# Rescheduling the ternary-weight setup across GpSimd and TensorE, with fewer waits around it

A Trainium2 kernel in raw Bass, reviewed for correctness before it was run.

## The reference

~~~python
import numpy as np
import jax
import jax.numpy as jnp
def _softmax(x, axis=-1):
    return jax.nn.softmax(x, axis=axis)
def _gelu(x):
    return jax.nn.gelu(x, approximate=True)
def _silu(x):
    return jax.nn.silu(x)
def _sigmoid(x):
    return jax.nn.sigmoid(x)
def _layernorm(x, axis=-1, eps=1e-05):
    m = jnp.mean(x, axis=axis, keepdims=True)
    v = jnp.var(x, axis=axis, keepdims=True)
    return (x - m) / jnp.sqrt(v + eps)
def _scatter_add(tgt, idx, src, axis=0):
    return tgt.at[idx].add(src)
def _segment_sum(src, seg, n):
    return jax.ops.segment_sum(src, seg, n)
kernel_name = 'mk_seq_postln_d1_jaxref_r2_a62a91'
def setup_inputs(seed: int=0):
    np.random.seed(seed)
    _w = jnp.asarray
    def _L0_attn_setup():
        import jax, jax.numpy as jnp
        import numpy as np
        B, L, H, P = (4, 2048, 512, 128)
        def _bin_op(ei, ej):
            A_i, Bu_i = ei
            A_j, Bu_j = ej
            return (A_j * A_i, A_j * Bu_i + Bu_j)
        def _s5(x, log_real, imag, B_real, B_imag, C_real, C_imag, D, log_Delta):
            Lam = jax.lax.complex(-jnp.exp(log_real), imag)
            B_tilde = jax.lax.complex(B_real, B_imag)
            C_tilde = jax.lax.complex(C_real, C_imag)
            Delta = jnp.exp(log_Delta)
            Lambda_bar = jnp.exp(Lam * Delta)
            Lam_safe = jnp.where(jnp.abs(Lam) < 1e-06, jnp.full_like(Lam, 1e-06), Lam)
            B_bar = ((Lambda_bar - 1.0) / Lam_safe)[:, None] * B_tilde
            Bu = x.astype(jnp.complex64) @ B_bar.T
            La = jnp.broadcast_to(Lambda_bar[None, None, :], Bu.shape)
            _, xs = jax.lax.associative_scan(_bin_op, (La, Bu), axis=1)
            ys = jnp.real(xs @ C_tilde.T) + D * x
            return jax.nn.gelu(ys, approximate=False)
        key = jax.random.key(seed)
        ks = jax.random.split(key, 17)
        std_b = 1.0 / H ** 0.5
        std_c = 1.0 / P ** 0.5
        d = {'x': jax.random.normal(ks[0], (B, L, H), dtype=jnp.float32)}
        for i, pfx in enumerate(['fwd', 'bwd']):
            o = 1 + 8 * i
            d[pfx + '_log_real'] = jax.random.normal(ks[o], (P,)) * 0.5
            d[pfx + '_imag'] = jax.random.normal(ks[o + 1], (P,))
            d[pfx + '_B_real'] = jax.random.normal(ks[o + 2], (P, H)) * std_b
            d[pfx + '_B_imag'] = jax.random.normal(ks[o + 3], (P, H)) * std_b
            d[pfx + '_C_real'] = jax.random.normal(ks[o + 4], (H, P)) * std_c
            d[pfx + '_C_imag'] = jax.random.normal(ks[o + 5], (H, P)) * std_c
            d[pfx + '_D'] = jnp.ones((H,), dtype=jnp.float32)
            d[pfx + '_log_Delta'] = jnp.zeros((P,), dtype=jnp.float32)
        return d
    _L0_attn_in = _L0_attn_setup()
    def _L0_ffn_setup():
        import jax, jax.numpy as jnp
        import numpy as np
        EPS = 1e-05
        @jax.custom_vjp
        def ste_quantize(w):
            scale = jnp.maximum(jnp.mean(jnp.abs(w)), EPS)
            return jnp.clip(jnp.round(w / scale), -1.0, 1.0)
        def _ste_fwd(w):
            return (ste_quantize(w), None)
        def _ste_bwd(_, g):
            return (g,)
        ste_quantize.defvjp(_ste_fwd, _ste_bwd)
        key = jax.random.key(seed)
        k1, k2 = jax.random.split(key)
        x = jax.random.normal(k1, (8, 4096, 512), dtype=jnp.float32)
        weight = jax.random.normal(k2, (512, 512), dtype=jnp.float32) * 0.02
        return {'x': x, 'weight': weight}
    _L0_ffn_in = _L0_ffn_setup()
    _d = {'L0_attn_x': _L0_attn_in['x'], 'L0_attn_fwd_log_real': _L0_attn_in['fwd_log_real'], 'L0_attn_fwd_imag': _L0_attn_in['fwd_imag'], 'L0_attn_fwd_B_real': _L0_attn_in['fwd_B_real'], 'L0_attn_fwd_B_imag': _L0_attn_in['fwd_B_imag'], 'L0_attn_fwd_C_real': _L0_attn_in['fwd_C_real'], 'L0_attn_fwd_C_imag': _L0_attn_in['fwd_C_imag'], 'L0_attn_fwd_D': _L0_attn_in['fwd_D'], 'L0_attn_fwd_log_Delta': _L0_attn_in['fwd_log_Delta'], 'L0_attn_bwd_log_real': _L0_attn_in['bwd_log_real'], 'L0_attn_bwd_imag': _L0_attn_in['bwd_imag'], 'L0_attn_bwd_B_real': _L0_attn_in['bwd_B_real'], 'L0_attn_bwd_B_imag': _L0_attn_in['bwd_B_imag'], 'L0_attn_bwd_C_real': _L0_attn_in['bwd_C_real'], 'L0_attn_bwd_C_imag': _L0_attn_in['bwd_C_imag'], 'L0_attn_bwd_D': _L0_attn_in['bwd_D'], 'L0_attn_bwd_log_Delta': _L0_attn_in['bwd_log_Delta'], 'L0_ffn_weight': _L0_ffn_in['weight']}
    _x0 = _d['L0_attn_x']
    _d['L0_attn_x'] = jax.random.normal(jax.random.fold_in(jax.random.key(seed), 1), (4, 2048, 512), dtype=_x0.dtype)
    del _x0
    return _d
def reference(L0_attn_x, L0_attn_fwd_log_real, L0_attn_fwd_imag, L0_attn_fwd_B_real, L0_attn_fwd_B_imag, L0_attn_fwd_C_real, L0_attn_fwd_C_imag, L0_attn_fwd_D, L0_attn_fwd_log_Delta, L0_attn_bwd_log_real, L0_attn_bwd_imag, L0_attn_bwd_B_real, L0_attn_bwd_B_imag, L0_attn_bwd_C_real, L0_attn_bwd_C_imag, L0_attn_bwd_D, L0_attn_bwd_log_Delta, L0_ffn_weight):
    def _L0_attn_ref(x, fwd_log_real, fwd_imag, fwd_B_real, fwd_B_imag, fwd_C_real, fwd_C_imag, fwd_D, fwd_log_Delta, bwd_log_real, bwd_imag, bwd_B_real, bwd_B_imag, bwd_C_real, bwd_C_imag, bwd_D, bwd_log_Delta):
        import jax, jax.numpy as jnp
        import numpy as np
        B, L, H, P = (4, 2048, 512, 128)
        def _bin_op(ei, ej):
            A_i, Bu_i = ei
            A_j, Bu_j = ej
            return (A_j * A_i, A_j * Bu_i + Bu_j)
        def _s5(x, log_real, imag, B_real, B_imag, C_real, C_imag, D, log_Delta):
            Lam = jax.lax.complex(-jnp.exp(log_real), imag)
            B_tilde = jax.lax.complex(B_real, B_imag)
            C_tilde = jax.lax.complex(C_real, C_imag)
            Delta = jnp.exp(log_Delta)
            Lambda_bar = jnp.exp(Lam * Delta)
            Lam_safe = jnp.where(jnp.abs(Lam) < 1e-06, jnp.full_like(Lam, 1e-06), Lam)
            B_bar = ((Lambda_bar - 1.0) / Lam_safe)[:, None] * B_tilde
            Bu = x.astype(jnp.complex64) @ B_bar.T
            La = jnp.broadcast_to(Lambda_bar[None, None, :], Bu.shape)
            _, xs = jax.lax.associative_scan(_bin_op, (La, Bu), axis=1)
            ys = jnp.real(xs @ C_tilde.T) + D * x
            return jax.nn.gelu(ys, approximate=False)
        y_f = _s5(x, fwd_log_real, fwd_imag, fwd_B_real, fwd_B_imag, fwd_C_real, fwd_C_imag, fwd_D, fwd_log_Delta)
        x_flip = jnp.flip(x, axis=1)
        y_b = _s5(x_flip, bwd_log_real, bwd_imag, bwd_B_real, bwd_B_imag, bwd_C_real, bwd_C_imag, bwd_D, bwd_log_Delta)
        return y_f + jnp.flip(y_b, axis=1)
    def _L0_ffn_ref(x, weight):
        import jax, jax.numpy as jnp
        import numpy as np
        EPS = 1e-05
        @jax.custom_vjp
        def ste_quantize(w):
            scale = jnp.maximum(jnp.mean(jnp.abs(w)), EPS)
            return jnp.clip(jnp.round(w / scale), -1.0, 1.0)
        def _ste_fwd(w):
            return (ste_quantize(w), None)
        def _ste_bwd(_, g):
            return (g,)
        ste_quantize.defvjp(_ste_fwd, _ste_bwd)
        w_ternary = ste_quantize(weight)
        scale = jnp.maximum(jnp.mean(jnp.abs(weight)), EPS)
        return jnp.einsum('bsi,oi->bso', x, w_ternary * scale)
    x = L0_attn_x
    x = _layernorm(x + _L0_attn_ref(x, L0_attn_fwd_log_real, L0_attn_fwd_imag, L0_attn_fwd_B_real, L0_attn_fwd_B_imag, L0_attn_fwd_C_real, L0_attn_fwd_C_imag, L0_attn_fwd_D, L0_attn_fwd_log_Delta, L0_attn_bwd_log_real, L0_attn_bwd_imag, L0_attn_bwd_B_real, L0_attn_bwd_B_imag, L0_attn_bwd_C_real, L0_attn_bwd_C_imag, L0_attn_bwd_D, L0_attn_bwd_log_Delta), axis=-1)
    x = _layernorm(x + _L0_ffn_ref(x, L0_ffn_weight), axis=-1)
    return x
_drawn_inputs = setup_inputs
def setup_inputs(seed=0):
    import zlib
    import numpy as np
    out = dict(_drawn_inputs(seed))
    spreads = {'L0_attn_fwd_D': (1.0, 0.2),
     'L0_attn_fwd_log_Delta': (0.0, 0.1),
     'L0_attn_bwd_D': (1.0, 0.2),
     'L0_attn_bwd_log_Delta': (0.0, 0.1)}
    factors = {}
    for name, (base, spread) in spreads.items():
        noise = np.random.default_rng([zlib.crc32(name.encode()), seed]).standard_normal(out[name].shape)
        drawn = base * np.exp(spread * noise) if base else spread * noise
        out[name] = jnp.asarray(drawn.astype(out[name].dtype))
    for name, factor in factors.items():
        out[name] = (out[name] * factor).astype(out[name].dtype)
    return out
~~~

## The kernel before

This version passed the check below.

Parts that the change does not touch are left out, as marked.

~~~python
import concourse.bass as bass
from concourse import mybir
from contextlib import ExitStack
import numpy as np
P = 128
NB, L, H = 4, 2048, 512
T = 512
NK = L // T
HB = H // P
TB = T // P
EPS = 1e-5
LAM_MIN = 1e-6
MAGIC = 12582912.0
TWO_PI = 2 * np.pi
PI_1 = float(np.float32(6.28125))
PI_2 = float(np.float32(TWO_PI - PI_1))
PI_3 = float(np.float32(TWO_PI - PI_1 - PI_2))
PI_DOWN = float(np.nextafter(np.float32(np.pi), np.float32(0)))
F_, B_ = 0, 1
def build(nc, x_d, bt_d, ct_d, wt_d, d_d, par_d, out_d):
    f32, f32r = mybir.dt.float32, mybir.dt.float32r
    ALU = mybir.AluOpType
    ACT = mybir.ActivationFunctionType
    AX = mybir.AxisListType.X
    ctx = ExitStack()
    with ctx:
        def sb(name, shape, dt=f32):
            return ctx.enter_context(nc.sbuf_tensor(name, [P] + shape, dt))
        def sem(name):
            return ctx.enter_context(nc.semaphore(name))
# ... lines 31 to 65 left out
        ones = sb("ones", [P])
        small = sb("small", [64])
        minus_half = sb("minus_half", [TB])
        rho = sb("rho", [2])
        scale = sb("scale", [1])
        pu = ctx.enter_context(nc.psum_tensor("pu", [P, 2, 2, T], f32))
        py = ctx.enter_context(nc.psum_tensor("py", [P, 4, T], f32))
# ... lines 73 to 81 left out
        phase_ready, sincos_ready = sem("phase_ready"), sem("sincos_ready")
        abs_sums, mean_abs, thresholds = sem("abs_sums"), sem("mean_abs"), sem("thresholds")
        ternary_ready, row_means, wc_ready = sem("ternary_ready"), sem("row_means"), sem("wc_ready")
        means_copied = sem("means_copied")
# ... lines 86 to 141 left out
        bt_raw = s[:, :, :].rearrange("p h (c q) -> p h c q", c=4)
        wt_raw = y[:, 0:HB, :]
        ternary = w[:, :, :]
        phase = y[:, HB:2 * HB, :].rearrange("p (d c) t -> p d c t", d=2)
        means = y[:, HB, :]
        th_hi = sb("th_hi", [2], f32r)
        lam_re, is_small, keep, lam_im = small[:, 22:24], small[:, 24:26], small[:, 26:28], small[:, 28:30]
        modulus, temp = small[:, 30:32], small[:, 32:34]
        lr, li, gain = small[:, 34:36], small[:, 36:38], small[:, 48:52]
        block = ctx.enter_context(nc.Block())
        @block.sync
        def _(sp):
            sp.dma_start(small[:, 0:6], par_d).then_inc(par_loaded, 16)
            sp.dma_start(bt_raw, bt_d).then_inc(bt_loaded, 16)
            def load_a(b, k):
# ... lines 157 to 161 left out
            def step(b, k):
                if first(b) and k == 0:
                    sp.dma_start(wt_raw, wt_d).then_inc(wt_loaded, 16)
                    sp.dma_start(ct[:, :, :], ct_d).then_inc(ct_loaded, 16)
                    sp.dma_start(d_sb[:, :, :], d_d).then_inc(ct_loaded, 16)
# ... lines 167 to 171 left out
                    if last(b):
                        sp.wait_ge(y_read, 2 * HB * (chunk_b(b, k) + 1))
                    sp.wait_ge(s_added, 1 + 2 * HB * chunk_b(b, k) + (HB if last(b) else 2 * HB))
                    sp.dma_start(x_b[:, :, :], x_d[bass.ds(chunk_b(b, k) + 1, 1)]
                                 .rearrange("o p h t -> p (o h) t")).then_inc(xb_loaded, 16)
            steps(sp, step)
            sp.wait_ge(stored, 16 + 16 * (NB * NK + 1))
        @block.tensor
        def _(pe):
            start(pe, y_done, ff_done)
            def u_products(b, k, directions=(F_, B_)):
                for d in directions:
                    if not (first(b) and k == 0):
                        pe.wait_ge(rotated, rotations(b, k) - (k == 0 or d == F_))
                    if first(b) and k == 0 and d == F_:
                        pe.wait_ge(bt_hi_ready, 1)
                    for c in range(2):
                        for h in range(HB):
                            if d == 0 and c == 0:
                                pe.wait_ge(x_hi_ready, HB * chunk_a(b, k) + h + 1)
                            nc.tensor.matmul(pu[:, d, c, :], bt_hi[:, h, 2 * d + c, :], x_hi[:, k % 2, h, :],
                                             start=(h == 0), stop=False)
                    if first(b) and k == 0:
                        pe.wait_ge(bt_lo_ready, d + 1)
                    for c in range(2):
                        for h in range(HB):
                            nc.tensor.matmul(pu[:, d, c, :], bt_lo[:, h, 2 * d + c, :], x_hi[:, k % 2, h, :],
                                             start=False, stop=False)
                    for c in range(2):
                        for h in range(HB):
                            if d == 0 and c == 0:
                                pe.wait_ge(x_lo_ready, HB * chunk_a(b, k) + h + 1)
                            mm = nc.tensor.matmul(pu[:, d, c, :], bt_hi[:, h, 2 * d + c, :], x_lo[:, k % 2, h, :],
                                                  start=False, stop=(h == HB - 1))
                    mm.then_inc(u_done, 1)
            def y_products(b, k, directions=(F_, B_)):
                n = chunk_b(b, k)
                for d in directions:
                    if d == F_:
                        pe.wait_ge(rotated, rotations(b, k) - (0 if last(b) and k else 2))
                    elif k == 0:
                        pe.wait_ge(rotated, rotations(b, 0))
                    if d == B_ and ahead(b, k) and k > 1:
                        pe.wait_ge(y_read, 2 * HB * (n - 1) + HB)
                    for h in range(HB):
                        if d == B_ and ahead(b, k):
                            acc = pu[:, h // 2, h % 2, :]
                        else:
                            acc = py[:, h, :]
                            if d == F_ and h < 2:
                                pe.wait_ge(w_ready, 1 + TB * n - 1 + h)
                            elif d == F_:
                                pe.wait_ge(t_squared, 1 + TB * n - 3 + h)
                            else:
                                pe.wait_ge(y_read, 2 * HB * n + h + 1)
                        for c in range(2):
                            states = (st_f[:, c, :] if d == F_ else
                                      st_b[:, bass.ds(slot(b - 1, k), 1), c, :].rearrange("p o t -> p (o t)"))
                            mm = nc.tensor.matmul(acc, ct[:, 2 * d + c, P * h:P * h + P], states,
                                                  start=(c == 0), stop=(c == 1))
                        mm.then_inc(y_done, 1)
            def feed_forward(b, k):
                n = chunk_b(b, k)
                pe.wait_ge(y_read, 2 * HB * (n + 1))
                pe.wait_ge(s_added, 1 + 2 * HB * (n + 1))
                def transpose(t):
                    if t >= 2:
                        pe.wait_ge(t_squared, 1 + TB * n + t - 1)
                    for h in range(HB):
                        mm = nc.tensor.transpose(py[:, 2 + t % 2, P * h:P * h + P], s[:, h, P * t:P * t + P],
                                                 ident[:, :])
                    mm.then_inc(t_done, 1)
                def high(t):
                    if t >= 2:
                        pe.wait_ge(w_ready, 1 + TB * n + t - 1)
                    for h in range(HB):
                        nc.tensor.matmul(py[:, t % 2, :], s_hi[:, h, P * t:P * t + P], wc[:, h, :],
                                         start=(h == 0), stop=False)
                def low(t):
                    for h in range(HB):
                        if t == 0:
                            pe.wait_ge(s_lo_ready, HB * n + h + 1)
                        mm = nc.tensor.matmul(py[:, t % 2, :], s_lo[:, h, P * t:P * t + P], wc[:, h, :],
                                              start=False, stop=(h == HB - 1))
                    mm.then_inc(ff_done, 1)
                transpose(0)
                pe.wait_ge(s_hi_ready, HB * (n + 1))
                high(0)
                transpose(1)
                high(1)
                low(0)
                low(1)
                for t in range(2, TB):
                    transpose(t)
                    high(t)
                    low(t)
            def mean_setup():
                pe.wait_ge(abs_sums, 1)
                pe.wait_ge(consts_ready, 1)
                nc.tensor.matmul(py[:, 0, 0:1], ones[:, :], small[:, 40:41], start=True, stop=True)\
                  .then_inc(mean_abs, 1)
            def row_means_setup():
                pe.wait_ge(ternary_ready, 1)
                for h in range(HB):
                    mm = nc.tensor.matmul(py[:, 1, :], ones[:, :], ternary[:, h, :],
                                          start=(h == 0), stop=(h == HB - 1))
                mm.then_inc(row_means, 1)
            def step(b, k):
                if first(b):
                    u_products(b, k)
                elif last(b):
                    y_products(b, k, [F_] if ahead(b, k) else [F_, B_])
                    if ahead(b, k + 1):
                        y_products(b, k + 1, [B_])
                elif k < NK - 1:
                    y_products(b, k)
                    u_products(b, k)
                else:
                    u_products(b, k, [F_])
                    y_products(b, k)
                    u_products(b, k, [B_])
                if not first(b):
                    feed_forward(b, k)
                if first(b) and k == 0:
                    mean_setup()
                if first(b) and k == 2:
                    row_means_setup()
                if first(b) and k == 3:
                    pe.wait_ge(wc_ready, HB)
                    pe.wait_ge(ct_ready, 1)
                    pe.wait_ge(ident_ready, 2)
            steps(pe, step)
        @block.scalar
        def _(act):
            start(act, t_squared, stored)
            act.wait_ge(theta_ready, 1)
            nc.scalar.activation(small[:, 60:62], small[:, 56:58], ACT.Sin)
            nc.scalar.activation(small[:, 58:60], small[:, 62:64], ACT.Sin, scale=-1.0).then_inc(first_sincos, 1)
            act.wait_ge(bt_loaded, 16)
            nc.scalar.activation(bt_hi[:, :, :, :], bt_raw, ACT.Copy).then_inc(bt_hi_ready, 1)
            def tables_setup():
                for d in (F_, B_):
                    act.wait_ge(phase_ready, d + 1)
                    nc.scalar.activation(tab_out[:, d, 1, :], phase[:, d, 0, :], ACT.Sin)
                    nc.scalar.activation(tab_out[:, d, 0, :], phase[:, d, 1, :], ACT.Sin, scale=-1.0)\
                      .then_inc(sincos_ready, 1)
                    if d == F_:
                        act.wait_ge(gain_ready, 1)
                    act.wait_ge(sincos_ready, d + 1)
                    nc.scalar.activation(phase[:, d, 0, :], tab_out[:, d, 1, :], ACT.Identity, scale=gain[:, 2 + d:3 + d])
                    nc.scalar.activation(phase[:, d, 1, :], tab_out[:, d, 1, :], ACT.Identity, scale=gain[:, d:d + 1])\
                      .then_inc(table_products, 1)
            def weights_setup():
                act.wait_ge(wt_loaded, 16)
                nc.scalar.activation(ternary, wt_raw, ACT.Abs, accum_out=small[:, 40:41]).then_inc(abs_sums, 1)
                act.wait_ge(ct_loaded, 32)
                for c in (1, 3):
                    neg = nc.scalar.activation(ct[:, c, :], ct[:, c, :], ACT.Copy, scale=-1.0)
                neg.then_inc(ct_ready, 1)
            def x_high(b, k):
                if not (first(b) and k < 2):
                    act.wait_ge(u_done, 2 * (chunk_a(b, k) - 1))
                act.wait_ge(xa_loaded, 16 * (chunk_a(b, k) + 1))
                for h in range(HB):
                    nc.scalar.activation(x_hi[:, k % 2, h, :], x_a[:, h, :], ACT.Copy).then_inc(x_hi_ready, 1)
            def final(b, k):
                n = chunk_b(b, k)
                act.wait_ge(shift_ready, n + 1)
                halves = 2 if last(b) and k == NK - 1 else 1
                rows = TB // halves
                for i in range(halves):
                    ts = range(rows * i, rows * (i + 1))
                    for t in ts:
                        fin = nc.scalar.activation(w[:, t, :], w[:, t, :], ACT.Identity,
                                                   bias=shift[:, t:t + 1], scale=rstd[:, t:t + 1])
                    fin.then_inc(final_ready, 1)
                    act.wait_ge(final_ready, n + 1 + i)
                    act.dma_start(out_d[bass.ds(n, 1), P * ts[0]:P * (ts[-1] + 1), :]
                                  .rearrange("o (t p) h -> p (o t) h", p=P), w[:, ts[0]:ts[-1] + 1, :])\
                       .then_inc(stored, 16)
            x_high(0, 0)
            def step(b, k):
                if first(b) and k == 0:
                    tables_setup()
                if not first(b):
                    n = chunk_b(b, k)
                    def s_high(h):
                        act.wait_ge(s_added, 1 + 2 * HB * n + HB + h + 1)
                        nc.scalar.activation(s_hi[:, h, :], s[:, h, :], ACT.Copy).then_inc(s_hi_ready, 1)
                    def gelu(n, j):
                        act.wait_ge(y_read, 2 * HB * n + j + 1)
                        nc.scalar.activation(y[:, j, :], y[:, j, :], ACT.Gelu).then_inc(gelu_ready, 1)
                    here, early = outputs(b, k)
                    for j in here:
                        if k and j == (6 if last(b) else 0 if k == NK - 1 else 2):
                            final(b, k - 1)
                        gelu(n, j)
                        if j >= HB + 2:
                            s_high(j - HB - 2)
                    s_high(HB - 2)
                    s_high(HB - 1)
                if not last(b):
                    x_high(*following(b, k))
                if first(b) and k == 0:
                    weights_setup()
                if first(b) and k == NK - 1:
                    act.wait_ge(row_means, 1)
                    nc.scalar.activation(means, py[:, 1, :], ACT.Copy).then_inc(means_copied, 1)
                if not first(b):
                    for t in range(TB):
                        act.wait_ge(t_done, TB * n + t + 1)
                        act.wait_ge(w_ready, 1 + TB * n + max(t - 1, 0))
                        bank = py[:, 2 + t % 2, :]
                        nc.scalar.activation(s_t[:, t % 2, :], bank, ACT.Copy,
                                             accum_out=sums[:, 0, t:t + 1]).then_inc(t_copied, 1)
                        act.wait_ge(t_copied, TB * n + t + 1)
                        nc.scalar.activation(bank, bank, ACT.Square,
                                             accum_out=sums[:, 1, t:t + 1]).then_inc(t_squared, 1)
                    for j in early:
                        gelu(n + 1, j)
                    if k == NK - 1:
                        final(b, k)
            steps(act, step)
        @block.gpsimd
        def _(pool):
            start(pool, s_added)
            count = [0]
            def link(ins):
                count[0] += 1
                ins.then_inc(pool_step, 1)
                pool.wait_ge(pool_step, count[0])
            nc.gpsimd.memset(minus_half[:, :], -0.5)
            link(nc.gpsimd.memset(small[:, 44:48], float(np.e)))
            pool.wait_ge(par_loaded, 16)
            nc.gpsimd.tensor_tensor(small[:, 8:12], small[:, 44:48], small[:, 0:4], ALU.pow).then_inc(exps_ready, 1)
            nc.gpsimd.memset(ones[:, :], 1.0 / H).then_inc(consts_ready, 1)
            nc.gpsimd.memset(ident[:, :], 0.0).then_inc(ident_ready, 1)
            pool.wait_ge(ident_ready, 1)
            nc.gpsimd.affine_select(out=ident[:, :], in_=ident[:, :], compare_op=ALU.not_equal, fill=1.0,
                                    base=0, pattern=[[-1, P]], channel_multiplier=1).then_inc(ident_ready, 1)
            def tt(out, a, b_, op):
                link(nc.gpsimd.tensor_tensor(out, a, b_, op))
            def ts(out, a, s1, s2, op1, op2=None):
                link(nc.gpsimd.tensor_scalar(out, a, s1, s2, op1, op2) if op2 else
                     nc.gpsimd.tensor_scalar(out, a, s1, s2, op1))
            def modulus_setup():
                pool.wait_ge(exps_ready, 1)
                tt(lam_re, small[:, 8:10], small[:, 8:10], ALU.mult)
                tt(is_small, small[:, 4:6], small[:, 4:6], ALU.mult)
                tt(is_small, is_small, lam_re, ALU.add)
                ts(is_small, is_small, LAM_MIN ** 2, None, ALU.is_lt)
                ts(keep, is_small, -1.0, 1.0, ALU.mult, ALU.add)
                ts(is_small, is_small, LAM_MIN, None, ALU.mult)
                tt(lam_re, small[:, 8:10], keep, ALU.mult)
                tt(lam_re, is_small, lam_re, ALU.subtract)
                tt(lam_im, small[:, 4:6], keep, ALU.mult)
                tt(modulus, lam_re, lam_re, ALU.mult)
                tt(temp, lam_im, lam_im, ALU.mult)
                nc.gpsimd.tensor_tensor(modulus, modulus, temp, ALU.add).then_inc(modulus_ready, 1)
            def gain_setup():
                pool.wait_ge(first_sincos, 1)
                pool.wait_ge(decay_ready, 1)
                tt(lr, small[:, 58:60], rho[:, :], ALU.mult)
                tt(li, small[:, 60:62], rho[:, :], ALU.mult)
                ts(lr, lr, -1.0, None, ALU.add)
                tt(gain[:, 0:2], lr, lam_re, ALU.mult)
                tt(temp, li, lam_im, ALU.mult)
                tt(gain[:, 0:2], gain[:, 0:2], temp, ALU.add)
                tt(gain[:, 2:4], li, lam_re, ALU.mult)
                tt(temp, lr, lam_im, ALU.mult)
                tt(gain[:, 2:4], gain[:, 2:4], temp, ALU.subtract)
                pool.wait_ge(inverse_ready, 1)
                nc.gpsimd.tensor_tensor(gain[:, 0:2], gain[:, 0:2], modulus, ALU.mult)
                nc.gpsimd.tensor_tensor(gain[:, 2:4], gain[:, 2:4], modulus, ALU.mult).then_inc(gain_ready, 1)
            modulus_setup()
            pool.wait_ge(exponent_ready, 1)
            nc.gpsimd.tensor_tensor(rho[:, :], small[:, 44:46], small[:, 12:14], ALU.pow).then_inc(decay_ready, 1)
            def weights_low(d):
                pool.wait_ge(bt_hi_ready, 1)
                c = slice(2 * d, 2 * d + 2)
                nc.gpsimd.tensor_tensor(bt_lo[:, :, c, :], bt_raw[:, :, c, :], bt_hi[:, :, c, :].bitcast(f32),
                                        ALU.subtract).then_inc(bt_lo_ready, 1)
            def ternary_setup():
                pool.wait_ge(thresholds, 1)
                link(nc.gpsimd.tensor_scalar(ternary, wt_raw, small[:, 41:42], None, ALU.is_gt))
                link(nc.gpsimd.tensor_scalar(wt_raw, wt_raw, small[:, 42:43], None, ALU.is_lt))
                nc.gpsimd.tensor_tensor(ternary, ternary, wt_raw, ALU.subtract).then_inc(ternary_ready, 1)
            def centre_setup():
                pool.wait_ge(means_copied, 1)
                for h in range(HB):
                    nc.gpsimd.tensor_tensor(wc[:, h, :], ternary[:, h, :], means, ALU.subtract)\
                      .then_inc(wc_ready, 1)
            def x_low(b, k):
                for h in range(HB):
                    pool.wait_ge(x_hi_ready, HB * chunk_a(b, k) + h + 1)
                    nc.gpsimd.tensor_tensor(x_lo[:, k % 2, h, :], x_a[:, h, :], x_hi[:, k % 2, h, :].bitcast(f32),
                                            ALU.subtract)\
                      .then_inc(x_lo_ready, 1)
            def norm_factors(b, k):
                n = chunk_b(b, k)
                pool.wait_ge(var_ready, n + 1)
                nc.gpsimd.tensor_tensor(rstd[:, :], var_e[:, :], minus_half[:, :], ALU.pow).then_inc(rstd_ready, 1)
                pool.wait_ge(rstd_ready, n + 1)
                nc.gpsimd.tensor_tensor(shift[:, :], neg_mean[:, :], rstd[:, :], ALU.mult).then_inc(shift_ready, 1)
            weights_low(F_)
            gain_setup()
            x_low(0, 0)
            weights_low(B_)
            def step(b, k):
                if not first(b):
                    here, early = outputs(b, k)
                    if k and not last(b):
                        norm_factors(b, k - 1)
                    n = chunk_b(b, k)
                    def s_low(h):
                        pool.wait_ge(s_hi_ready, HB * n + h + 1)
                        nc.gpsimd.tensor_tensor(s_lo[:, h, :], s[:, h, :], s_hi[:, h, :].bitcast(f32),
                                                ALU.subtract).then_inc(s_lo_ready, 1)
                    def add(n, j):
                        h = j % HB
                        if j == 0:
                            pool.wait_ge(xb_loaded, 16 * (n + 1))
                            pool.wait_ge(ff_done, 1 + TB * n)
                        pool.wait_ge(gelu_ready, 2 * HB * n + j + 1)
                        if j >= HB:
                            pool.wait_ge(s_added, 1 + 2 * HB * n + h + 1)
                        nc.gpsimd.tensor_tensor(s[:, h, :], (x_b if j < HB else s)[:, h, :], y[:, j, :],
                                                ALU.add).then_inc(s_added, 1)
                    for j in here:
                        add(n, j)
                    for h in range(HB):
                        s_low(h)
                if first(b) and k == NK - 1:
                    centre_setup()
                if not last(b):
                    x_low(*following(b, k))
                if first(b) and k == 1:
                    ternary_setup()
                if not first(b):
                    for j in early:
                        add(n + 1, j)
                    if k == NK - 1 or last(b):
                        norm_factors(b, k)
            steps(pool, step)
        @block.vector
        def _(dve):
            start(dve, w_ready)
            count = [0]
            def link(ins):
                count[0] += 1
                ins.then_inc(setup_step, 1)
                dve.wait_ge(setup_step, count[0])
            V = nc.vector
            def tables_setup():
                jv = z
                link(V.memset(st_f[:, 0, :], 1.0))
                link(V.tensor_tensor_scan(jv[:, 0, :], st_f[:, 0, :], st_f[:, 0, :], 0.0, ALU.mult, ALU.add))
                link(V.tensor_copy(jv[:, 1, ::-1], jv[:, 0, :]))
                dve.wait_ge(exps_ready, 1)
                delta, theta = small[:, 10:12], small[:, 14:16]
                link(V.scalar_tensor_tensor(out=small[:, 12:14], in0=small[:, 8:10], scalar=-1.0, in1=delta,
                                            op0=ALU.mult, op1=ALU.mult))
                V.tensor_tensor(theta, small[:, 4:6], delta, ALU.mult).then_inc(exponent_ready, 1)
                dve.wait_ge(exponent_ready, 1)
                turns, th_lo = small[:, 16:18], small[:, 20:22]
                link(V.tensor_scalar(turns, theta, 1 / TWO_PI, MAGIC, ALU.mult, ALU.add))
                link(V.tensor_scalar(turns, turns, MAGIC, None, ALU.subtract))
                for part in (PI_1, PI_2, PI_3):
                    link(V.scalar_tensor_tensor(out=theta, in0=turns, scalar=-part, in1=theta,
                                                op0=ALU.mult, op1=ALU.add))
                first_sin, first_cos = small[:, 56:58], small[:, 62:64]
                link(V.tensor_scalar(first_sin, theta, PI_DOWN, -PI_DOWN, ALU.min, ALU.max))
                link(V.scalar_tensor_tensor(out=first_cos, in0=first_sin, scalar=-1.0, in1=first_sin,
                                            op0=ALU.mult, op1=ALU.max))
                V.tensor_scalar(first_cos, first_cos, float(np.pi / 2), None, ALU.subtract).then_inc(theta_ready, 1)
                link(V.tensor_copy(th_hi[:, :], theta))
                link(V.tensor_tensor(th_lo, theta, th_hi[:, :].bitcast(f32), ALU.subtract))
                for d in (F_, B_):
                    ph, q = phase[:, d, 0, :], phase[:, d, 1, :]
                    link(V.tensor_scalar(ph, jv[:, d, :], th_hi[:, d:d + 1].bitcast(f32), None, ALU.mult))
                    link(V.tensor_scalar(q, jv[:, d, :], theta[:, d:d + 1], 1 / TWO_PI, ALU.mult, ALU.mult))
                    link(V.tensor_scalar(q, q, MAGIC, MAGIC, ALU.add, ALU.subtract))
                    link(V.scalar_tensor_tensor(out=ph, in0=q, scalar=-PI_1, in1=ph, op0=ALU.mult, op1=ALU.add))
                    link(V.scalar_tensor_tensor(out=ph, in0=q, scalar=-PI_2, in1=ph, op0=ALU.mult, op1=ALU.add))
                    link(V.scalar_tensor_tensor(out=ph, in0=jv[:, d, :], scalar=th_lo[:, d:d + 1], in1=ph,
                                                op0=ALU.mult, op1=ALU.add))
                    link(V.tensor_scalar(ph, ph, PI_DOWN, -PI_DOWN, ALU.min, ALU.max))
                    link(V.scalar_tensor_tensor(out=q, in0=ph, scalar=-1.0, in1=ph, op0=ALU.mult, op1=ALU.max))
                    V.tensor_scalar(q, q, float(np.pi / 2), None, ALU.subtract).then_inc(phase_ready, 1)
                    if d == F_:
                        dve.wait_ge(modulus_ready, 1)
                        V.reciprocal(modulus, modulus).then_inc(inverse_ready, 1)
            def tab_in_setup(d):
                dve.wait_ge(table_products, d + 1)
                if d == F_:
                    dve.wait_ge(gain_ready, 1)
                cos = tab_out[:, d, 0, :]
                V.scalar_tensor_tensor(out=tab_in[:, d, 0, :], in0=cos, scalar=gain[:, d:d + 1],
                                       in1=phase[:, d, 0, :], op0=ALU.mult, op1=ALU.add)
                link(V.scalar_tensor_tensor(out=tab_in[:, d, 1, :], in0=cos, scalar=gain[:, 2 + d:3 + d],
                                            in1=phase[:, d, 1, :], op0=ALU.mult, op1=ALU.subtract))
            def ternary_setup():
                dve.wait_ge(mean_abs, 1)
                link(V.tensor_scalar(scale[:, :], py[:, 0, 0:1], 1.0 / H, EPS, ALU.mult, ALU.max))
                link(V.tensor_scalar(small[:, 41:42], scale[:, :], 0.5, None, ALU.mult))
                V.tensor_scalar(small[:, 42:43], scale[:, :], -0.5, None, ALU.mult).then_inc(thresholds, 1)
            def wide(table):
                return table.to_broadcast([P, 2, T])
            def rotate_in(b, k, d, done):
                n = 2 * chunk_a(b, k) + d
                dve.wait_ge(rotated, done)
                dve.wait_ge(u_done, n + 1)
                V.tensor_tensor(prod[:, 0, :, :], pu[:, d, :, :], wide(tab_in[:, d, 0:1, :]), ALU.mult)
                V.tensor_tensor(pu[:, d, :, :], pu[:, d, :, :], wide(tab_in[:, d, 1:2, :]), ALU.mult)\
                 .then_inc(in_products, 1)
                dve.wait_ge(in_products, n + 1)
                if d == F_:
                    sl = bass.ds(slot(b, NK - 1 - k), 1)
                    re, im = v_f[:, sl, 0, :], v_f[:, sl, 1, :]
                    re, im = (v.rearrange("p o t -> p (o t)") for v in (re, im))
                else:
                    re, im = v_b[:, 0, :], v_b[:, 1, :]
                V.tensor_tensor(re, prod[:, 0, 0, :], pu[:, d, 1, :], ALU.subtract)
                V.tensor_tensor(im, prod[:, 0, 1, :], pu[:, d, 0, :], ALU.add).then_inc(rotated, 1)
            def rotate_out(n, d, re, im, z_ready, products):
                dve.wait_ge(z_ready, n + 1)
                V.tensor_tensor(prod[:, 0, :, :], z[:, :, :], wide(tab_out[:, d, 0:1, :]), ALU.mult)
                V.tensor_tensor(prod[:, 1, :, :], z[:, :, :], wide(tab_out[:, d, 1:2, :]), ALU.mult)\
                 .then_inc(products, 1)
                dve.wait_ge(products, n + 1)
                V.tensor_tensor(re, prod[:, 0, 0, :], prod[:, 1, 1, :], ALU.subtract)
                V.tensor_tensor(im, prod[:, 0, 1, :], prod[:, 1, 0, :], ALU.add).then_inc(rotated, 1)
            def scan_b(b, k, c, done):
                dve.wait_ge(rotated, done)
                if k == 0:
                    init = 0.0
                else:
                    init = st_b[:, bass.ds(slot(b, NK - k), 1), c, 0:1].rearrange("p o t -> p (o t)")
                op = V.tensor_tensor_scan(z[:, c, ::-1], rho[:, B_:B_ + 1].to_broadcast([P, T]), v_b[:, c, ::-1],
                                          init, ALU.mult, ALU.add)
                if c:
                    op.then_inc(zb_ready, 1)
            def out_b(b, k):
                sl = bass.ds(slot(b, NK - 1 - k), 1)
                re, im = (st_b[:, sl, c, :].rearrange("p o t -> p (o t)") for c in range(2))
                if not first(b):
                    dve.wait_ge(y_done, 1 + 2 * HB * (chunk_b(b, k) + 1))
                rotate_out(chunk_a(b, k), B_, re, im, zb_ready, outb_products)
            def scan_f(b, k, c, done):
                dve.wait_ge(rotated, done)
                if k == 0:
                    init = 0.0
                else:
                    init = st_f[:, c, T - 1:T]
                sl = bass.ds(slot(b - 1, k), 1)
                op = V.tensor_tensor_scan(z[:, c, :], rho[:, F_:F_ + 1].to_broadcast([P, T]),
                                          v_f[:, sl, c, :].rearrange("p o t -> p (o t)"), init, ALU.mult, ALU.add)
                if c:
                    op.then_inc(zf_ready, 1)
            def out_f(b, k):
                n = chunk_b(b, k)
                rotate_out(n, F_, st_f[:, 0, :], st_f[:, 1, :], zf_ready, outf_products)
# ... lines 634 to 647 left out
            def norm(b, k, between=()):
# ... lines 649 to 671 left out
                V.scalar_tensor_tensor(out=gap_sq[:, :], in0=mean_gap[:, :], scalar=H / 4, in1=mean_gap[:, :],
                                       op0=ALU.mult, op1=ALU.mult).then_inc(gap_squared, 1)
                V.tensor_scalar(neg_mean[:, :], mean_sum[:, :], -0.5, None, ALU.mult)
                dve.wait_ge(gap_squared, n + 1)
                V.tensor_tensor(gap_sq[:, :], gap_sq[:, :], sq_sum[:, :], ALU.add)
# ... lines 677 to 734 left out
def kernel(**inputs):
# ... lines 736 to 752 left out
    args = [nc.dram_tensor(f"{n}_dram", v.shape, _mybir.dt.from_np(v.dtype), kind="ExternalInput").ap()
            for n, v in arrays.items()]
    out = nc.dram_tensor("out_dram", (NB * NK, T, H), _mybir.dt.float32, kind="ExternalOutput").ap()
# ... lines 756 to 759 left out
~~~

## The change

The ternary quantisation of the feed-forward weight moves one chunk later in the first batch: GpSimd runs it at k == 2, and TensorE forms the row means at k == 3, just before it waits for the centred weights. At that point the mean of the absolute weights is long finished, so GpSimd goes straight into the comparisons. The two comparisons are issued back to back, and one completion wait before the subtraction covers both. The aim is to take stalls out of the early pipeline without changing any arithmetic.

~~~diff
--- before.py
+++ after.py
@@ -293,11 +293,10 @@
                 if not first(b):
                     feed_forward(b, k)
                 if first(b) and k == 0:
                     mean_setup()
-                if first(b) and k == 2:
+                if first(b) and k == 3:
                     row_means_setup()
-                if first(b) and k == 3:
                     pe.wait_ge(wc_ready, HB)
                     pe.wait_ge(ct_ready, 1)
                     pe.wait_ge(ident_ready, 2)
             steps(pe, step)
@@ -451,10 +450,9 @@
                 c = slice(2 * d, 2 * d + 2)
                 nc.gpsimd.tensor_tensor(bt_lo[:, :, c, :], bt_raw[:, :, c, :], bt_hi[:, :, c, :].bitcast(f32),
                                         ALU.subtract).then_inc(bt_lo_ready, 1)
             def ternary_setup():
-                pool.wait_ge(thresholds, 1)
-                link(nc.gpsimd.tensor_scalar(ternary, wt_raw, small[:, 41:42], None, ALU.is_gt))
+                nc.gpsimd.tensor_scalar(ternary, wt_raw, small[:, 41:42], None, ALU.is_gt)
                 link(nc.gpsimd.tensor_scalar(wt_raw, wt_raw, small[:, 42:43], None, ALU.is_lt))
                 nc.gpsimd.tensor_tensor(ternary, ternary, wt_raw, ALU.subtract).then_inc(ternary_ready, 1)
             def centre_setup():
                 pool.wait_ge(means_copied, 1)
@@ -504,9 +502,9 @@
                 if first(b) and k == NK - 1:
                     centre_setup()
                 if not last(b):
                     x_low(*following(b, k))
-                if first(b) and k == 1:
+                if first(b) and k == 2:
                     ternary_setup()
                 if not first(b):
                     for j in early:
                         add(n + 1, j)
~~~

## The check

The check is the build for the chip, then a run in the instruction-level simulator with its race detector on. The run must end, and the outputs must be finite and agree with the reference within bounds. The ways it can end:

A. it passes
B. a data race: two accesses to the same memory (SBUF, PSUM or DRAM) that nothing orders, a PSUM bank conflict among them
C. a semaphore race: a wait that different increments can meet, or an increment or clear that is not ordered with a wait and can change what the wait sees
D. deadlock or hang: instructions wait on each other for ever, whether the build finds the cycle, the simulator stops, or the run times out
E. NaN or inf turns up in an output or on the way
F. wrong values: finite, but they differ from the reference by more than the check allows
G. a read of memory that was never written or still holds another tile's data, or an access out of bounds
H. the build refuses the kernel: no space, an operand or instruction that the hardware rules do not allow, or a check of the builder such as low-precision accumulation
I. the chip stops the program with an error

## The review, before the run

**Thresholds, `small[:, 41:43]` (least trusted).** VectorE writes both columns in its `ternary_setup`, ending in `.then_inc(thresholds, 1)`. GpSimd reads them as pointer scalars in the `is_gt` and `is_lt` instructions. The only direct edge was `pool.wait_ge(thresholds, 1)`, now deleted, and no other visible wait uses `thresholds`. Safety therefore needs a transitive path.

The best path starts at what GpSimd has waited for when it reaches `ternary_setup` at k == 2:
- `x_low(*following(0, 2))` handles chunk 3 and waits `x_hi_ready` up to 16.
- ScalarE's `x_high` for chunk 3 waited `u_done >= 2 * (3 - 1) = 4`, so TensorE finished the u products of chunks 0 and 1.
- Before chunk 1, TensorE ran `mean_setup`, so the mean matmul was issued. That orders the input of the VectorE threshold code, not its output.
- Chunk 1's products waited `rotated` through `rotations(0, 1)`. The -1 for F_ and 0 for B_ fit the two `rotate_in` calls of chunk 0.

So GpSimd knows only that VectorE passed `rotate_in(0, 0, B_)`. VectorE's `ternary_setup` waits `mean_abs`. That needs ScalarE's `weights_setup`, which follows `tables_setup` and `x_high` of chunk 1. Its natural place in the VectorE stream is after chunk 0's rotations, beside `scan_b`/`out_b` or in the next step. Nothing visible carries such a point to GpSimd. The VectorE step body is not shown; a call before `rotate_in(0, 0, B_)` would close the path, but would stall VectorE on `mean_abs`.

The extra chunk of delay probably makes the values right in simulated time. Delay is not an ordering edge, so a race detector would still report the VectorE write against the GpSimd read.

**Dropped link on the first comparison.** It reads `wt_raw` and the second overwrites `wt_raw`. This is a same-engine write after read, elementwise on the same partitions. VectorE uses the same shape on `pu` in `rotate_in`. The subtraction reads `ternary` after the second comparison's `link`, whose completion covers the earlier instruction. The last two `gain` multiplies rely on the same rule through one `gain_ready`. `count` advances only inside `link`, so `pool_step` stays consistent. Safe.

**`wt_raw` and `ternary` against ScalarE.** The `Abs` reads `wt_raw` and writes `ternary` at k == 0, after `wt_loaded`. GpSimd waits for `x_hi_ready` of later chunks, produced after it in ScalarE's stream. Ordered without `thresholds`.

**TensorE order.** `row_means_setup` still waits `ternary_ready`. It writes `py[:, 1, :]`, a different 2 KiB bank from the mean in `py[:, 0, 0:1]`. ScalarE copies after `row_means`; GpSimd centres after `means_copied`; TensorE then waits `wc_ready, HB`. Later writes to `py[:, 0, :]` come after larger `rotated` waits, which cover VectorE's read of the mean.

**Deadlock.** GpSimd at k == 2 finishes chunk 3's `x_low` before the ternary work, so TensorE's chunk 3 products can run. At k == 3 ScalarE does `x_high(1, 0)`, which needs `u_done >= 6`, and then waits `row_means`. TensorE supplies both without needing GpSimd's `centre_setup` first. `centre_setup` needs `means_copied`, then frees TensorE. No cycle.

**Reuse of `y` and `w`.** `means` overwrites `phase` only at k == 3, after the tables are consumed. Batch 1 uses of `y` and `w` follow TensorE's `wc_ready` wait. Safe.

**Shapes, dtypes, numerics.** Unchanged. A threshold read that actually came early would meet unwritten bytes, but the timing makes that unlikely.

Chances: A 17%, B 74%, C 2%, D 2%, E 1%, F 2%, G 1%, H 1%, I 0%.

Forecast: B

## The result

The version failed with a data race.

~~~text
RaceCondition: Single-core race (core 0)
READ(small) without proper synchronization with prior op WRITE(small) which is DVE instruction #48, but this READ is only synchronized with DVE instructions through #46.
Prior Instruction I-2955 : DVE TensorScalarPtr wait:S[setup_step]>=32 out=[dt.float32@small_set+41:[[64, 128], [1, 1]]] in=[dt.float32@scale_set:[[1, 128], [1, 1]], 0.5] op0=AluOpType.mult reverse0=False op1=AluOpType.bypass reverse1=False apply_transpose=False is_tensor_scalar_addr=False is_scalar_tensor_tensor=False is_tensor_tensor_scan=False negate_second_output=False  update:S[setup_step]++1
Current Instruction I-2348 :  PL TensorScalarPtr out=[dt.float32@w_set:[[2048, 128], [1, 2048]]] in=[dt.float32@y_set:[[4096, 128], [1, 2048]], dt.float32@small_set+41:[[64, 128], [1, 1]]] op0=AluOpType.is_gt reverse0=False op1=AluOpType.bypass reverse1=False apply_transpose=False is_tensor_scalar_addr=False is_scalar_tensor_tensor=False is_tensor_tensor_scan=False negate_second_output=False 
~~~

## The repair

A later version passed the same check. Against the failing version:

~~~diff
--- before.py
+++ after.py
@@ -445,19 +445,21 @@
             modulus_setup()
             pool.wait_ge(exponent_ready, 1)
             nc.gpsimd.tensor_tensor(rho[:, :], small[:, 44:46], small[:, 12:14], ALU.pow).then_inc(decay_ready, 1)
             def weights_low(d):
                 pool.wait_ge(bt_hi_ready, 1)
                 c = slice(2 * d, 2 * d + 2)
                 nc.gpsimd.tensor_tensor(bt_lo[:, :, c, :], bt_raw[:, :, c, :], bt_hi[:, :, c, :].bitcast(f32),
                                         ALU.subtract).then_inc(bt_lo_ready, 1)
             def ternary_setup():
-                nc.gpsimd.tensor_scalar(ternary, wt_raw, small[:, 41:42], None, ALU.is_gt)
+                pool.wait_ge(thresholds, 1)
+                link(nc.gpsimd.tensor_scalar(ternary, wt_raw, small[:, 41:42], None, ALU.is_gt))
+            def ternary_end():
                 link(nc.gpsimd.tensor_scalar(wt_raw, wt_raw, small[:, 42:43], None, ALU.is_lt))
                 nc.gpsimd.tensor_tensor(ternary, ternary, wt_raw, ALU.subtract).then_inc(ternary_ready, 1)
             def centre_setup():
                 pool.wait_ge(means_copied, 1)
                 for h in range(HB):
                     nc.gpsimd.tensor_tensor(wc[:, h, :], ternary[:, h, :], means, ALU.subtract)\
                       .then_inc(wc_ready, 1)
             def x_low(b, k):
                 for h in range(HB):
@@ -497,20 +499,22 @@
                                                 ALU.add).then_inc(s_added, 1)
                     for j in here:
                         add(n, j)
                     for h in range(HB):
                         s_low(h)
                 if first(b) and k == NK - 1:
                     centre_setup()
                 if not last(b):
                     x_low(*following(b, k))
+                if first(b) and k == 1:
+                    ternary_setup()
                 if first(b) and k == 2:
-                    ternary_setup()
+                    ternary_end()
                 if not first(b):
                     for j in early:
                         add(n + 1, j)
                     if k == NK - 1 or last(b):
                         norm_factors(b, k)
             steps(pool, step)
         @block.vector
         def _(dve):
             start(dve, w_ready)
~~~

## Which parts matter

Each of these was run through the same check:

- only the part of the repair at lines 454 to 454 (from `nc.gpsimd.tensor_scalar(ternary, wt_raw, small[:, 41:42], None, ALU.is`) of the failing version: deadlocked ("DeadlockException: Deadlock detected! / simulate(): machine quiescent with 31 timeline(s) still parked — deadlock: /   core 0 I-1625: parked on SemWait { wait: SyncWait { sync_type: semaphore, id: 124, ant_name: Some("row_means"), wait_mode: sem_ge_imm, wait_value: Some(1), wait_reg: None }, receive_overhead_ns: 8 }")

## Why

**The missing edge.** VectorE's `ternary_setup` writes `small[:, 41:42]`, then `small[:, 42:43]`, and signals `.then_inc(thresholds, 1)` on the second write. GpSimd reads column 41 in `nc.gpsimd.tensor_scalar(ternary, wt_raw, small[:, 41:42], None, ALU.is_gt)`. The change deleted `pool.wait_ge(thresholds, 1)`, the only direct edge between them. Moving the call from k == 1 to k == 2 delays the read but does not replace that edge.

**The numbers in the message.** Count the VectorE instructions in the printed code, leaving out waits:
- The tables up to `th_lo` take 15.
- The F_ phase takes 9, the reciprocal 1 and the B_ phase 9, which makes 34.
- Two calls of `tab_in_setup` add 4, which makes 38.
- Two calls of `rotate_in` for chunk 0 add 8, which makes 46.

The `scale` instruction is then #47, the write of column 41 is #48 and the write of column 42 is #49. The semaphore agrees. There are 29 `link` calls in `tables_setup`, two in `tab_in_setup` and one for `scale`, which gives `wait:S[setup_step]>=32` on the prior instruction. The VectorE step body and the `start` and `rotations` helpers are left out, so the order and the `rotated` counts waited for are inferred from this match.

**Why the path stops at #46.** At k == 2 GpSimd first runs `x_low` for chunk 3, which waits on `x_hi_ready`. ScalarE's `x_high` for chunk 3 had waited for `u_done` of 4, so the products of chunks 0 and 1 were done. TensorE's chunk 1 products had waited on `rotated` for chunk 0's two rotations. The last of those increments is VectorE #46. The threshold writes come just after it, and nothing carries them to GpSimd. The `is_lt` read of column 42 lacks the same edge; the tool stopped at the first read.

**The repair.** The cure is the restored `pool.wait_ge(thresholds, 1)`. The increment sits on #49, and VectorE waits for #48 through `link` before issuing #49, so the one wait covers both columns. This is a real ordering edge and does more than quiet the checker.

The rest is scheduling. `ternary_setup` returns to k == 1 with the first comparison, and the new `ternary_end` runs the second comparison and the subtraction at k == 2. The TensorE change, `row_means_setup` at k == 3, stays in the passing version, so it is not the cause.

**The run of one part.** Applying only the edit at line 454 also inserts `def ternary_end():`, so the second comparison and the subtraction move into a function that nothing calls. On TensorE, `row_means_setup` waits on `ternary_ready` before the matmul that increments `row_means`. The only increment of `ternary_ready` is the uncalled subtraction. ScalarE at k == NK - 1 therefore parks on `row_means`, as printed. This is a missing increment and comes from the split of the repair. The run ended in the deadlock and printed no race, which agrees with the wait being the cure but does not prove it alone.

**Not settled.** Restoring only `pool.wait_ge(thresholds, 1)` inside the k == 2 call should order both threshold reads (not run). Whether the checker would accept the two comparisons without the `link` between them is also open: the repair put that `link` back, and the failing run stopped earlier.

## On a chip

It could do harm: the Trainium skill's architecture overview says the engines run in parallel and synchronise only through semaphores, so a GpSimd that arrives early would compare against old bytes in `small` and could build a wrong ternary weight. Whether GpSimd would ever arrive that early on a chip is not shown; the chunk of delay makes it unlikely but nothing forbids it.

## The review in hindsight

The review was right on the letter and on the place. The deciding step was to look for a transitive path once the direct wait was gone, and to follow it semaphore by semaphore: `x_hi_ready`, then `u_done` of 4, then `rotated`. Its statement that "GpSimd knows only that VectorE passed `rotate_in(0, 0, B_)`" is the same point as the tool's "only synchronized with DVE instructions through #46".

It also separated delay from ordering: "Delay is not an ordering edge". That kept the move to k == 2 from passing for a substitute.

One item is neither confirmed nor refuted by the run. The dropped `link` between the comparisons was called "Safe" because both are elementwise on the same partitions of one engine, with VectorE's in-place multiply on `pu` and GpSimd's last two `gain` multiplies as precedents. The failing run stopped before it could confirm this for GpSimd, and the repair restored the `link`.

## What to carry to other kernels

When a wait is removed because the producer finished long ago, find another chain of semaphores from the producer's last write to the consumer, and name the exact instruction that chain reaches. A chain that ends a few instructions short of the write does not order that write, however much time lies between. When a function is split in a repair, check that each piece is still called, since an increment left in an uncalled piece can park its waiters and whatever depends on them.
